# A change to a kernel

A Trainium2 kernel in raw Bass. Each change is traced through the code before it is run; then its result is given, and at the end why.

## The inputs

From the reference program:

~~~python
kernel_name = 'mk_xattn_seq_d2_seqx_r8_a4de69'
~~~

The reference program's inputs, by name, type and shape:

~~~text
x: float32 [4, 256, 256]
ctx_1024: float32 [4, 512, 128]
mask_BxS2_bk0: bool [4, 512]
L0_xattn_W_mem: float32 [256, 128]
L0_xattn_W_gate: float32 [256, 512]
L0_xattn_b_gate: float32 [256]
L0_xattn_norm_w: float32 [256]
L1_xattn_ln_q_g: float32 [256]
L1_xattn_ln_q_b: float32 [256]
L1_xattn_Wq: float32 [256, 1024]
L1_xattn_Wkv: float32 [128, 2048]
L1_xattn_Wo: float32 [1024, 256]
L1_xattn_attn_gate: float32 [1]
L1_xattn_ln_ff_g: float32 [256]
L1_xattn_ln_ff_b: float32 [256]
L1_xattn_W1: float32 [256, 1024]
L1_xattn_W2: float32 [1024, 256]
L1_xattn_ff_gate: float32 [1]
~~~

## The kernel

This version passes the check below. Parts that the changes do not touch are left out, as marked.

~~~python
from contextlib import ExitStack
import concourse.bass as bass
from concourse import mybir
F32 = mybir.dt.float32
F32R = mybir.dt.float32r
BF16 = mybir.dt.bfloat16
U8 = mybir.dt.uint8
I32 = mybir.dt.int32
ALU = mybir.AluOpType
ACT = mybir.ActivationFunctionType
AX_X = mybir.AxisListType.X
P = 128
BANK = 512
HI, LO = 0, 1
MASKED = -(2.0 ** 100)
RMS_EPS = 1e-6
LN_EPS = 1e-5
def gated_attention_block(nc, x, ctx_in, mask, w_mem, w_gate, b_gate, norm_w, lnq_g, lnq_b, wq, wkv, wo,
                          attn_gate, lnf_g, lnf_b, w1, w2, ff_gate, out):
    B, N, D = x.shape
    M, E = ctx_in.shape[1:]
    INNER = wq.shape[1]
    FF = w1.shape[1]
    DH = 64
    H = INNER // DH
    T = N // P
    KT = M // P
    K = D // P
    PAIRS = H // 2
    FM = FF // P
    HOT = KT - 1
    assert (T, KT, K, DH * 2, D, E) == (2, 4, 2, P, 2 * P, P)
    def prologue():
        yield ("xT", 0)
        yield ("ctxT", 0)
        yield ("weights",)
        yield ("y", 0)
        yield ("scores", "ctx", 0, 0)
        yield ("exp", "ctx", 0, 0)
        for b in range(1, B):
            yield ("ctxT", b)
        yield ("norm", "ctx", 0, 0)
        yield ("spread", "ctx", 0, 0)
        yield ("qbias",)
        yield ("u", 0)
        yield ("gate", 0)
        yield ("fuse", 0)
        yield ("rms", 0)
        yield ("splitq",)
        yield ("ln1", 0)
        yield ("hbias",)
        for pair in range(PAIRS):
            yield ("k", "hot", pair)
        yield ("xhat", 0)
        yield ("xhT", 0)
        for s in range(KT):
            yield ("v", "hot", s, 0)
            yield ("v", "hot", s, 1)
        yield ("q", 0, 0)
        yield ("splito",)
    def body(nt):
        units = 4 * nt
        held = None
        def finish(between=()):
            if held:
                yield ("spread", *held)
            yield from between
            if held:
                if held[0] == "ctx":
                    yield ("u", held[1])
                else:
                    yield ("av", *held[1:])
                    if (held[2] + 1) % nt == 0:
                        yield ("wo", held[1], held[2] // nt)
                        if held[2] == units - 1:
                            yield ("ln2", held[1])
        for b in range(B):
            more = b + 1 < B
            if nt > 1:
                yield from finish()
                held = None
                for pair in range(PAIRS):
                    yield ("k", b, pair)
                for s in range(KT):
                    yield ("v", b, s, 0)
                    yield ("v", b, s, 1)
            for u in range(units):
                yield ("scores", "head", b, u)
                fill = [("exp", "head", b, u)]
                if u % nt == nt - 1 and u // nt < 3:
                    fill.append(("q", b, u // nt + 1))
                if more:
                    fill += {0: [("xT", b + 1), ("y", b + 1)], 2: [("gate", b + 1), ("fuse", b + 1)],
                             3: [("rms", b + 1)]}.get(u, [])
                else:
                    fill += {0: [("x2hat", 0), ("h2T", 0, 0)], 1: [("x2hat", 1), ("h2T", 0, 1)]}.get(u, [])
                if not more and u == 3 * nt:
                    fill.append(("split1",))
                yield from finish(fill)
                if more and u == 3:
                    yield ("ln1", b + 1)
                yield ("norm", "head", b, u)
                held = ("head", b, u)
                if more and u == 0:
                    yield ("scores", "ctx", b + 1, 0)
                    yield from finish([("exp", "ctx", b + 1, 0)])
                    yield ("norm", "ctx", b + 1, 0)
                    held = ("ctx", b + 1, 0)
            if more:
                yield ("xhat", b + 1)
                yield ("xhT", b + 1)
                yield ("q", b + 1, 0)
        yield from finish()
        yield ("split2",)
        yield ("x2hat", 2)
        for m in range(FM):
            yield ("ff1", 0, m)
        yield ("h2T", 1, 0)
        yield ("x2hat", 3)
        yield ("ff2", 0, 0)
        yield ("h2T", 1, 1)
        for i in range(1, 2 * T):
            yield ("ff2", 0, i)
        for m in range(FM):
            yield ("ff1", 1, m)
        for i in range(2 * T):
            yield ("ff2", 1, i)
    with ExitStack() as stack:
        def sb(name, shape, dt=F32):
            return stack.enter_context(nc.sbuf_tensor(name, shape, dt))
        def sem(name):
            return stack.enter_context(nc.semaphore(name))
        def psum(name, shape):
            return stack.enter_context(nc.psum_tensor(name, shape, F32))
# ... lines 135 to 137 left out
        mask_u8 = sb("mask_u8", [1, B * M], U8)
        mask_bias = sb("mask_bias", [1, B * M], BF16)
        tile_any = sb("tile_any", [1, B * KT])
        flag_work = sb("flag_work", [1, 4 * B])
        short_flag = sb("short_flag", [1, 1], I32)
# ... lines 143 to 145 left out
        wmem_sb = sb("wmem_sb", [P, K, E])
# ... lines 147 to 150 left out
        bgate_row = sb("bgate_row", [1, D])
        normw_sb = sb("normw_sb", [P, D])
        lncol = sb("lncol", [P, 4, K])
        gates = sb("gates", [P, 4])
        q_scale = sb("q_scale", [P, K])
# ... lines 156 to 160 left out
        wkv_sb = sb("wkv_sb", [P, 2 * INNER])
# ... lines 162 to 165 left out
        xhat = sb("xhat", [P, T, D])
# ... lines 167 to 175 left out
        ve2 = sb("ve2", [P, B, T])
        rstd2 = sb("rstd2", [P, B, T])
        q_sb = sb("q_sb", [P, PAIRS, N])
        RING = 4
# ... lines 180 to 182 left out
        expd = sb("expd", [P, RING, BANK])
        probs = sb("probs", [P, RING, BANK])
# ... lines 185 to 188 left out
        xT = l0_region[:, 0:512].rearrange("p (k n) -> p k n", k=K)
# ... lines 190 to 192 left out
        kv_start = nc.sbuf_base
        k_split = sb("k_split", [P, PAIRS, KT, 2, P])
        v_sb = sb("v_sb", [P, KT, INNER])
        w2_pair = nc.alloc_sbuf_tensor_at("w2_pair", [P, 2, FM, D], F32R, offset=kv_start)
        gelu_pair = nc.alloc_sbuf_tensor_at("gelu_pair", [P, 2, FM, 2 * N], F32R, offset=kv_start + 16384)
        h2T_pair = nc.alloc_sbuf_tensor_at("h2T_pair", [P, 2, K, 2 * N], F32R, offset=l0_start)
        bank = [psum(f"bank{i}", [P, BANK]) for i in range(8)]
        GEN, PROJ, SC, SPREAD, CONTEXT = bank[0:2], bank[2], bank[3:5], bank[5:7], bank[7]
# ... lines 201 to 206 left out
        w_in = {n: sem(f"{n}_in") for n in ("mask", "wmem", "wgate", "bgate", "normw", "lncol", "gates", "wkv",
                                            "wq", "wo", "w1", "w2")}
        const_ready = sem("const_ready")
        flag_ready = sem("flag_ready")
# ... lines 211 to 214 left out
        pe = {k: sem(f"pe_{k}") for k in ("xT", "ctxT", "gatew", "gatem", "qbias", "hbias", "y", "scores", "spread",
                                          "u", "gate", "xhT", "k", "v", "q", "av", "wo", "h2T", "ff1", "ff2")}
        act = {k: sem(f"act_{k}") for k in ("xT", "y", "exp", "spread", "u", "tanh", "square", "xhT", "k", "v", "o",
                                            "h2T", "gelu", "geluhi", "wsplit", "gatew")}
        dve = {k: sem(f"dve_{k}") for k in ("ctxT", "gatew", "gatem", "qbias", "hbias", "negmax", "rcp", "spread",
                                            "gated", "ms", "ve", "xhat", "xhT", "k", "v", "q", "o", "wo",
                                            "ve2", "x2hat", "h2T", "gelu", "out", "wsplit", "mask")}
        pool = {k: sem(f"pool_{k}") for k in ("rms", "rstd", "probs", "rstd2", "wsplit")}
        PRO = list(prologue())
        plans = {nt: PRO + list(body(nt)) for nt in (1, KT)}
        def counts(nt):
            seen, place = {}, {}
            for st in plans[nt]:
                seen[st[0]] = seen.get(st[0], 0) + 1
                place[st] = seen[st[0]]
            return place
        class Path:
            def __init__(self, nt):
                self.nt = nt
                self.plan = plans[nt]
                self.at = counts(nt)
                self.units = 4 * nt
                self.heads = 4 // nt
                self.general = []
                for st in self.plan:
                    n = {"xT": 1, "ctxT": 1, "weights": 4, "qbias": 1, "y": 1, "u": 1, "gate": 2, "xhT": 1, "k": 1,
                         "v": 1, "q": 1, "hbias": 1, "h2T": 1, "ff1": 1, "ff2": 1}.get(st[0], 0)
                    self.general += [(st, i) for i in range(n)]
                self.use = {key: n for n, key in enumerate(self.general)}
            def bank(self, st, i=0):
                return GEN[self.use[(st, i)] % len(GEN)]
            def bank_free(self, st, i=0):
                n = self.use[(st, i)] - len(GEN)
                if n < 0:
                    return []
                old, j = self.general[n]
                c = self.at[old]
                return {
                    "xT": [(act["xT"], c)], "ctxT": [(dve["ctxT"], c)],
                    "weights": [[(dve["gatew"], 1)], [(dve["gatew"], 2)], [(act["gatew"], 1)],
                                [(dve["gatem"], 1)]][j] if old[0] == "weights" else None,
                    "qbias": [(dve["qbias"], 1)], "hbias": [(dve["hbias"], 1)],
                    "y": [(act["y"], c)], "u": [(act["u"], c)], "gate": [(dve["gated"], T * (c - 1) + j + 1)],
                    "xhT": [(dve["xhT"], c)], "k": [(dve["k"], c), (act["k"], c)],
                    "v": [(act["v"], (c + 1) // 2)] if c % 2 else [(dve["v"], c // 2)],
                    "q": [(dve["q"], c)], "h2T": [(dve["h2T"], c)],
                    "ff1": [(act["gelu"], c)], "ff2": [(dve["out"], c)],
                }[old[0]]
            def score_no(self, kind, b, u, t):
                return T * (self.at[("scores", kind, b, u)] - 1) + t
            def last_unit(self, pair):
                return (2 * pair + 1) // self.heads
            def quads(self, b, u):
                return 4 * b + (u + 1) // self.nt
            def keys_of(self, b):
                return "hot" if self.nt == 1 else b
        paths = {nt: Path(nt) for nt in (1, KT)}
        def split_matmul(bank_ap, lhs, rhs, start, stop):
            for n, (a, c) in enumerate(((HI, HI), (HI, LO), (LO, HI))):
                last = nc.tensor.matmul(bank_ap, lhs(a), rhs(c), start=start and n == 0, stop=stop and n == 2)
            return last
        def spread_to(eng, path, st, t):
            kind, b, u = st[1:]
            if kind == "ctx":
                if b:
                    eng.wait_ge(pe["u"], b)
                return ctx_probsT[:, :, t * P:(t + 1) * P]
            unit = b * path.units + u
            if unit >= 2:
                eng.wait_ge(pe["av"], unit - 1)
            return probsT[:, unit % 2, :, t * P:(t + 1) * P]
        block = stack.enter_context(nc.Block())
        @block.sync
        def _(sp):
            def load(dst, src, s):
                sp.dma_start(dst, src).then_inc(s, 16)
            def load_x(b):
                load(x_sb[:, b * T:(b + 1) * T, :], x[b].rearrange("(t p) d -> p t d", p=P), x_in[b])
            def load_ctx(b):
                load(ctx_sb[:, b * KT:(b + 1) * KT, :], ctx_in[b].rearrange("(t p) e -> p t e", p=P), ctx_in_sem[b])
            load_x(0)
            load_ctx(0)
            load(wmem_sb[:, :, :], w_mem.rearrange("(p k) e -> p k e", k=K), w_in["wmem"])
            load(wgate_sb[:, :, :], w_gate.rearrange("(k p) f -> p k f", p=P), w_in["wgate"])
            load(mask_u8[:, :], mask.rearrange("(a b) m -> a (b m)", a=1), w_in["mask"])
            load(bgate_row[:, :], b_gate.rearrange("(a d) -> a d", a=1), w_in["bgate"])
            load(stage[:, :].rearrange("p (k n) -> p k n", k=K), wq.rearrange("(p k) n -> p k n", k=K), w_in["wq"])
            for b in range(1, B):
                load_ctx(b)
            load(w1_sb[:, :, :], w1.rearrange("(p k) n -> p k n", k=K), w_in["w1"])
            load(wkv_sb[:, :], wkv, w_in["wkv"])
            for b in range(1, B):
                load_x(b)
            sp.wait_ge(act["wsplit"], 1)
            sp.wait_ge(dve["wsplit"], 1)
            sp.wait_ge(pe["qbias"], 1)
            load(stage[:, :].rearrange("p (i n) -> p i n", n=D), wo.rearrange("(i p) n -> p i n", p=P), w_in["wo"])
            sp.wait_ge(act["wsplit"], 2)
            sp.wait_ge(pool["wsplit"], 1)
            load(stage[:, :].rearrange("p (i n) -> p i n", n=D), w2.rearrange("(i p) n -> p i n", p=P), w_in["w2"])
            for b in range(B):
# ... lines 316 to 331 left out
            def run(path, plan):
                for st in plan:
                    c = path.at[st]
                    if st[0] == "norm":
                        for t in range(T):
                            n = path.score_no(*st[1:], t)
                            r, hb = n % RING, (path.heads if st[1] == "head" else 1)
                            gp.wait_ge(dve["rcp"], n + 1)
                            if n >= RING:
                                gp.wait_ge(pe["spread"], n - RING + 1)
                            nc.gpsimd.tensor_tensor(
                                probs[:, r, :].rearrange("p (h k) -> p h k", h=hb),
                                expd[:, r, :].rearrange("p (h k) -> p h k", h=hb),
                                row_rcp[:, r, 0:hb].rearrange("p (h k) -> p h k", k=1).to_broadcast([P, hb, BANK // hb]),
                                ALU.mult).then_inc(pool["probs"], 1)
                    elif st[0] == "rms":
                        gp.wait_ge(dve["ms"], c)
                        if c > 1:
                            gp.wait_ge(dve["ve"], c - 1)
                        nc.gpsimd.tensor_tensor(rms_r[:, :], ms[:, :], half_pow[:, :], ALU.pow).then_inc(pool["rms"], 1)
                    elif st[0] == "ln1":
                        gp.wait_ge(dve["ve"], c)
                        if c > 1:
                            gp.wait_ge(dve["xhat"], c - 1)
                        nc.gpsimd.tensor_tensor(rstd[:, :], ve[:, :], half_pow[:, :], ALU.pow).then_inc(pool["rstd"], 1)
                    elif st[0] == "ln2":
                        gp.wait_ge(dve["ve2"], c)
                        nc.gpsimd.tensor_tensor(rstd2[:, st[1], :], ve2[:, st[1], :], half_pow[:, :], ALU.pow
                                                ).then_inc(pool["rstd2"], 1)
                    elif st[0] == "splito":
                        gp.wait_ge(act["wsplit"], 2)
                        nc.gpsimd.tensor_tensor(wo_pair[:, LO, :], stage[:, :], wo_pair[:, HI, :].bitcast(F32),
                                                ALU.subtract).then_inc(pool["wsplit"], 1)
# ... lines 365 to 373 left out
        def _(sc):
            with nc.allow_non_contiguous_dma(reason="single values"):
                sc.dma_start(gates[:, 0:1], attn_gate.rearrange("(a c) -> a c", a=1).to_broadcast([P, 1])
                             ).then_inc(w_in["gates"], 16)
                sc.dma_start(gates[:, 1:2], ff_gate.rearrange("(a c) -> a c", a=1).to_broadcast([P, 1])
                             ).then_inc(w_in["gates"], 16)
            sc.dma_start(normw_sb[:, :], norm_w.rearrange("(a d) -> a d", a=1).to_broadcast([P, D])
                         ).then_inc(w_in["normw"], 16)
            for i, v in enumerate((lnq_g, lnq_b, lnf_g, lnf_b)):
                sc.dma_start(lncol[:, i, :], v.rearrange("(p k) -> p k", k=K)).then_inc(w_in["lncol"], 16)
            def run(path, plan):
                for st in plan:
                    kind, c = st[0], path.at[st]
                    if kind == "xT":
                        b = st[1]
                        sc.wait_ge(pe["xT"], c)
                        if b:
                            sc.wait_ge(pe["gate"], T * b)
                        nc.scalar.copy(xT, path.bank(st)[:, :].rearrange("p (k n) -> p k n", k=K)
                                       ).then_inc(act["xT"], 1)
                    elif kind == "weights":
                        sc.wait_ge(pe["gatew"], 3)
                        nc.scalar.copy(gate_mem[:, D:2 * D].rearrange("e (p k) -> e k p", k=K),
                                       path.bank(st, 2)[:, 0:D].rearrange("e (k p) -> e k p", k=K)
                                       ).then_inc(act["gatew"], 1)
                        sc.wait_ge(w_in["gates"], 32)
                        nc.scalar.activation(gates[:, 2:4], gates[:, 0:2], ACT.Tanh).then_inc(gates_ready, 1)
                    elif kind == "y":
                        sc.wait_ge(pe["y"], c)
                        if c > 1:
                            sc.wait_ge(pe["scores"], path.score_no("ctx", st[1] - 1, 0, T - 1) + 1)
                        nc.scalar.activation(yT, path.bank(st)[:, 0:N], ACT.Copy, scale=D ** -0.5
                                             ).then_inc(act["y"], 1)
                    elif kind == "exp":
                        for t in range(T):
# ... lines 409 to 411 left out
                            if n >= RING:
                                sc.wait_ge(pool["probs"], n - RING + 1)
                            w = BANK // hb
                            for h in range(hb):
                                last = nc.scalar.activation(
                                    expd[:, r, h * w:(h + 1) * w], SC[n % 2][:, h * w:(h + 1) * w], ACT.Exp,
                                    bias=neg_max[:, r, h:h + 1], accum_out=row_sum[:, r, h:h + 1])
                            last.then_inc(act["exp"], 1)
                    elif kind == "spread":
                        n = path.score_no(*st[1:], 0)
# ... lines 422 to 456 left out
                    elif kind == "v" and st[3] == 0:
                        sc.wait_ge(pe["v"], c)
                        if c > 2 * KT:
                            sc.wait_ge(act["v"], (c + 1) // 2 - KT)
                        nc.scalar.copy(v_sb[:, st[2], 0:BANK], path.bank(st)[:, :]).then_inc(act["v"], 1)
                    elif kind == "av":
                        b, u = st[1:]
                        if (u + 1) % path.nt == 0:
                            g = path.quads(b, u)
                            sc.wait_ge(pe["av"], c)
                            if g > 2:
                                sc.wait_ge(pe["wo"], g - 2)
                            nc.scalar.copy(oT_pair[:, HI, (g - 1) % 2, :, :],
                                           CONTEXT[:, :].rearrange("p (j n) -> p j n", j=2)).then_inc(act["o"], 1)
                    elif kind == "splitq":
                        sc.wait_ge(w_in["wq"], 16)
                        sc.wait_ge(dve["mask"], 2)
                        for k in range(K):
                            last = nc.scalar.activation(wq_p[:, HI, k, :], wq_raw[:, k, :], ACT.Copy,
                                                        scale=q_scale[:, k:k + 1])
                        last.then_inc(act["wsplit"], 1)
                    elif kind == "splito":
                        sc.wait_ge(w_in["wo"], 16)
                        nc.scalar.copy(wo_pair[:, HI, :], stage[:, :]).then_inc(act["wsplit"], 1)
                    elif kind == "split1":
                        sc.wait_ge(w_in["w1"], 16)
                        sc.wait_ge(pe["q"], path.at[("q", B - 1, 3)])
                        for k in range(K):
                            last = nc.scalar.activation(w1_p[:, HI, k, :], w1_sb[:, k, :], ACT.Copy,
                                                        scale=lncol[:, 2, k:k + 1])
                        last.then_inc(act["wsplit"], 1)
                    elif kind == "split2":
                        sc.wait_ge(w_in["w2"], 16)
                        sc.wait_ge(pe["scores"], path.score_no("head", B - 1, path.units - 1, T - 1) + 1)
                        nc.scalar.copy(w2_pair[:, HI, :, :], stage[:, :].rearrange("p (i n) -> p i n", n=D)
                                       ).then_inc(act["wsplit"], 1)
                    elif kind == "h2T":
                        f, half = st[1:]
                        sc.wait_ge(pe["h2T"], c)
                        if f:
                            sc.wait_ge(pe["ff1"], FM * f)
                        else:
                            sc.wait_ge(pe["gate"], T * B)
                        nc.scalar.copy(h2T_pair[:, HI, :, half * N:(half + 1) * N],
                                       path.bank(st)[:, :].rearrange("p (k n) -> p k n", k=K)
                                       ).then_inc(act["h2T"], 1)
                    elif kind == "ff1":
                        f, m = st[1:]
                        sc.wait_ge(pe["ff1"], c)
                        if c == 1:
                            sc.wait_ge(dve["hbias"], 1)
                            sc.wait_ge(pool["probs"], T * path.at[("scores", "head", B - 1, path.units - 1)])
                            sc.wait_ge(pe["av"], path.at[("av", B - 1, path.units - 1)])
                        if c > RING:
                            sc.wait_ge(dve["gelu"], c - RING)
                        nc.scalar.activation(expd[:, (c - 1) % RING, :], path.bank(st)[:, :], ACT.Gelu,
                                             bias=h_bias[:, m:m + 1]).then_inc(act["gelu"], 1)
                        if f:
                            sc.wait_ge(pe["ff2"], 2 * T * f)
                        sc.wait_ge(act["gelu"], c)
                        nc.scalar.copy(gelu_pair[:, HI, m, :], expd[:, (c - 1) % RING, :]).then_inc(act["geluhi"], 1)
            run(paths[1], PRO)
            sc.wait_ge(flag_ready, 1)
            short = sc.value_load(short_flag[0:1, 0:1], min_val=0, max_val=1)
            with sc.If(short == 1):
# ... lines 522 to 525 left out
        def _(ve_):
            def chain(ins):
                flag_count[0] += 1
                ins.then_inc(flag_step, 1)
                ve_.wait_ge(flag_step, flag_count[0])
            flag_count = [0]
            def norm_stats(tiles, dst, b_tiles):
                for i, t in enumerate(tiles):
                    last = nc.vector.bn_stats(stats[:, i, :], x_sb[:, t, :])
                chain(last)
                for i, t in enumerate(tiles):
                    last = nc.vector.bn_aggr(dst[:, b_tiles + i, :], stats[:, i, :])
                chain(last)
            def run(path, plan):
                for st in plan:
# ... lines 541 to 548 left out
                                                  ).then_inc(dve["gatew"], 1)
                        ve_.wait_ge(pe["gatem"], 1)
                        nc.vector.tensor_copy(gate_mem[:, 0:D], path.bank(st, 3)[:, 0:D]).then_inc(dve["gatem"], 1)
                    elif kind == "qbias":
                        ve_.wait_ge(pe["qbias"], 1)
                        nc.vector.tensor_scalar(q_bias[:, :], path.bank(st)[:, 0:PAIRS], DH ** -0.5, None, ALU.mult
                                                ).then_inc(dve["qbias"], 1)
                    elif kind == "hbias":
                        ve_.wait_ge(pe["hbias"], 1)
                        nc.vector.tensor_copy(h_bias[:, :], path.bank(st)[:, 0:FM]).then_inc(dve["hbias"], 1)
                    elif kind == "scores":
                        for t in range(T):
                            n = path.score_no(*st[1:], t)
                            r, hb = n % RING, (path.heads if st[1] == "head" else 1)
                            ve_.wait_ge(pe["scores"], n + 1)
                            nc.vector.tensor_reduce(neg_max[:, r, 0:hb],
                                                    SC[n % 2][:, :].rearrange("p (h k) -> p h k", h=hb),
                                                    AX_X, ALU.max, negate=True).then_inc(dve["negmax"], 1)
                    elif kind == "norm":
                        for t in range(T):
                            n = path.score_no(*st[1:], t)
                            r, hb = n % RING, (path.heads if st[1] == "head" else 1)
                            ve_.wait_ge(act["exp"], n + 1)
                            nc.vector.reciprocal(row_rcp[:, r, 0:hb], row_sum[:, r, 0:hb]).then_inc(dve["rcp"], 1)
                    elif kind == "spread":
# ... lines 574 to 687 left out
                    elif kind == "x2hat":
                        b = st[1]
                        ve_.wait_ge(pool["rstd2"], path.at[("ln2", b)])
                        if c == 1:
                            ve_.wait_ge(pe["xhT"], B)
                        else:
                            ve_.wait_ge(pe["h2T"], c - 1)
                        for t in range(T):
                            last = nc.vector.tensor_scalar(xhat[:, t, :], x_sb[:, b * T + t, :],
                                                           mean_var2[:, b * T + t, 0:1], rstd2[:, b, t:t + 1],
                                                           ALU.subtract, ALU.mult)
                        last.then_inc(dve["x2hat"], 1)
                    elif kind == "h2T":
                        f, half = st[1:]
                        ve_.wait_ge(act["h2T"], c)
                        nc.vector.tensor_tensor(h2T_pair[:, LO, :, half * N:(half + 1) * N],
                                                path.bank(st)[:, :].rearrange("p (k n) -> p k n", k=K),
                                                h2T_pair[:, HI, :, half * N:(half + 1) * N].bitcast(F32),
                                                ALU.subtract).then_inc(dve["h2T"], 1)
                    elif kind == "ff1":
                        f, m = st[1:]
                        ve_.wait_ge(act["geluhi"], c)
                        nc.vector.tensor_tensor(gelu_pair[:, LO, m, :], expd[:, (c - 1) % RING, :],
                                                gelu_pair[:, HI, m, :].bitcast(F32), ALU.subtract
                                                ).then_inc(dve["gelu"], 1)
                    elif kind == "ff2":
                        f, i = st[1:]
                        tile = 2 * T * f + i
                        ve_.wait_ge(pe["ff2"], c)
                        nc.vector.scalar_tensor_tensor(
                            x_sb[:, tile, :], path.bank(st)[:, 0:D], gates[:, 3:4], x_sb[:, tile, :],
                            ALU.mult, ALU.add).then_inc(dve["out"], 1)
            ve_.wait_ge(w_in["mask"], 16)
            nc.vector.tensor_scalar(mask_bias[:, :], mask_u8[:, :], 1.0, -MASKED, ALU.subtract, ALU.mult
                                    ).then_inc(dve["mask"], 1)
            chain(nc.vector.reduce_max(tile_any[:, :], mask_u8[:, :].rearrange("a (t n) -> a t n", n=P), AX_X))
            any_v = tile_any[:, :].rearrange("a (b t) -> a b t", t=KT)
            chain(nc.vector.reduce_max(flag_work[:, 0:B], any_v[:, :, 0:HOT], AX_X))
            chain(nc.vector.tensor_scalar(flag_work[:, B:2 * B], flag_work[:, 0:B], -1.0, 1.0, ALU.mult, ALU.add))
            chain(nc.vector.tensor_tensor(flag_work[:, 2 * B:3 * B], flag_work[:, B:2 * B], any_v[:, :, HOT], ALU.mult))
            nc.vector.tensor_reduce(short_flag[:, :], flag_work[:, 2 * B:3 * B], AX_X, ALU.min).then_inc(flag_ready, 1)
            ve_.wait_ge(w_in["lncol"], 64)
            nc.vector.tensor_scalar(q_scale[:, :], lncol[:, 0, :], DH ** -0.5, None, ALU.mult).then_inc(dve["mask"], 1)
            ve_.wait_ge(dve["mask"], 2)
            run(paths[1], PRO)
            before = flag_count[0]
            ve_.wait_ge(flag_ready, 1)
            short = ve_.value_load(short_flag[0:1, 0:1], min_val=0, max_val=1)
            with ve_.If(short == 1):
# ... lines 737 to 741 left out
        def _(te):
            def free(path, st, i=0):
                for s, v in path.bank_free(st, i):
                    te.wait_ge(s, v)
            def run(path, plan):
                for st in plan:
                    kind, c = st[0], path.at[st]
                    if kind == "xT":
# ... lines 750 to 752 left out
                        for k in range(K):
                            for t in range(T):
                                last = nc.tensor.transpose(path.bank(st)[:, k * N + t * P:k * N + (t + 1) * P],
                                                           x_sb[:, b * T + t, k:D:K], ident[:, :])
                        last.then_inc(pe["xT"], 1)
                    elif kind == "ctxT":
                        b = st[1]
# ... lines 760 to 765 left out
                    elif kind == "weights":
                        te.wait_ge(w_in["wgate"], 16)
                        for i in range(2):
                            free(path, st, i)
# ... lines 770 to 772 left out
                                        path.bank(st, i)[:, k * D + dt * P:k * D + (dt + 1) * P],
                                        wgate_sb[:, dt, i * D + k:(i + 1) * D:K], ident[:, :])
                            last.then_inc(pe["gatew"], 1)
                        te.wait_ge(w_in["wmem"], 16)
                        free(path, st, 2)
                        for k in range(K):
                            last = nc.tensor.transpose(path.bank(st, 2)[:, k * P:(k + 1) * P], wmem_sb[:, k, :],
# ... lines 780 to 787 left out
                    elif kind in ("qbias", "hbias"):
                        if kind == "qbias":
                            te.wait_ge(w_in["wq"], 16)
                            te.wait_ge(w_in["lncol"], 64)
                        else:
                            te.wait_ge(w_in["w1"], 16)
                        free(path, st)
                        shift = lncol[:, 1 if kind == "qbias" else 3, :]
# ... lines 796 to 799 left out
                                                        shift[:, k:k + 1], start=k == 0, stop=k == K - 1)
                        last.then_inc(pe[kind], 1)
                    elif kind == "y":
                        te.wait_ge(act["xT"], c)
                        free(path, st)
                        for k in range(K):
                            last = nc.tensor.matmul(path.bank(st)[:, 0:N], wmem_sb[:, k, :], xT[:, k, :],
                                                    start=k == 0, stop=k == K - 1)
                        last.then_inc(pe["y"], 1)
                    elif kind == "scores":
                        what, b, u = st[1:]
                        for t in range(T):
                            n = path.score_no(what, b, u, t)
                            if n >= 2:
                                te.wait_ge(act["exp"], n - 1)
                            toks = slice(t * P, (t + 1) * P)
                            if what == "ctx":
                                if t == 0:
                                    te.wait_ge(act["y"], path.at[("y", b)])
                                    te.wait_ge(dve["ctxT"], path.at[("ctxT", b)])
                                last = nc.tensor.matmul(SC[n % 2][:, :], yT[:, toks], ctxT[:, b, :],
                                                        start=True, stop=True)
# ... lines 822 to 966 left out
                    elif kind == "ff1":
                        f, m = st[1:]
                        if m == 0:
                            te.wait_ge(dve["h2T"], 2 * (f + 1))
                            if f == 0:
                                te.wait_ge(dve["wsplit"], 2)
                        free(path, st)
                        for k in range(K):
                            last = split_matmul(path.bank(st)[:, :], lambda a: w1_p[:, a, k, m * P:(m + 1) * P],
                                                lambda a: h2T_pair[:, a, k, :], k == 0, k == K - 1)
                        last.then_inc(pe["ff1"], 1)
                    elif kind == "ff2":
                        f, i = st[1:]
                        toks = slice(i * P, (i + 1) * P)
                        if i == 0 and f == 0:
                            te.wait_ge(dve["wsplit"], 3)
                        free(path, st)
                        for m in range(FM):
                            if i == 0:
                                te.wait_ge(dve["gelu"], FM * f + m + 1)
                            last = split_matmul(path.bank(st)[:, 0:D], lambda a: gelu_pair[:, a, m, toks],
                                                lambda a: w2_pair[:, a, m, :], m == 0, m == FM - 1)
                        last.then_inc(pe["ff2"], 1)
            te.wait_ge(const_ready, 3)
            run(paths[1], PRO)
            te.wait_ge(flag_ready, 1)
            te.wait_ge(dve["mask"], 1)
            short = te.value_load(short_flag[0:1, 0:1], min_val=0, max_val=1)
            with te.If(short == 1):
# ... lines 996 to 998 left out
_INS = ['x', 'ctx_1024', 'mask_BxS2_bk0', 'L0_xattn_W_mem', 'L0_xattn_W_gate', 'L0_xattn_b_gate', 'L0_xattn_norm_w',
        'L1_xattn_ln_q_g', 'L1_xattn_ln_q_b', 'L1_xattn_Wq', 'L1_xattn_Wkv', 'L1_xattn_Wo', 'L1_xattn_attn_gate',
        'L1_xattn_ln_ff_g', 'L1_xattn_ln_ff_b', 'L1_xattn_W1', 'L1_xattn_W2', 'L1_xattn_ff_gate']
def kernel(**inputs):
# ... lines 1003 to 1008 left out
    for name in _INS:
        a = _np.ascontiguousarray(inputs[name])
        arrays[f"in_{name}_dram"] = a
        args.append(nc.dram_tensor(f"in_{name}_dram", a.shape, _mybir.dt.from_np(a.dtype), kind="ExternalInput").ap())
    shape = inputs['x'].shape
    args.append(nc.dram_tensor("out_0_dram", shape, _mybir.dt.float32, kind="ExternalOutput").ap())
# ... lines 1015 to 1018 left out
~~~

## The check

Each version is built for the chip and then run in the instruction-level simulator with its race detector on. The run must end, and the outputs must be finite and agree with the reference within bounds. A version can fail by a data race, a semaphore race, a deadlock, NaN or inf, wrong values, a read of memory that it has not written, or a refusal by the build. The simulator fills memory that was never written with NaN and refuses most reads of bytes that still belong to an earlier tile.

## Change 1, to the kernel above

~~~diff
--- before.py
+++ after.py
@@ -32,94 +32,122 @@
     assert (T, KT, K, DH * 2, D, E) == (2, 4, 2, P, 2 * P, P)
     def prologue():
         yield ("xT", 0)
+        yield ("y", 0)
         yield ("ctxT", 0)
-        yield ("weights",)
-        yield ("y", 0)
         yield ("scores", "ctx", 0, 0)
         yield ("exp", "ctx", 0, 0)
+        yield ("norm", "ctx", 0, 0)
+        yield ("weights",)
         for b in range(1, B):
             yield ("ctxT", b)
-        yield ("norm", "ctx", 0, 0)
         yield ("spread", "ctx", 0, 0)
-        yield ("qbias",)
+        yield ("k", "hot", 0)
+        yield ("k", "hot", 1)
         yield ("u", 0)
+        yield ("k", "hot", 2)
+        yield ("k", "hot", 3)
         yield ("gate", 0)
         yield ("fuse", 0)
         yield ("rms", 0)
+        yield ("k", "hot", 4)
+        yield ("k", "hot", 5)
+        yield ("ln1", 0)
+        yield ("xT", 1)
+        yield ("mask",)
+        yield ("k", "hot", 6)
+        yield ("k", "hot", 7)
         yield ("splitq",)
-        yield ("ln1", 0)
-        yield ("hbias",)
-        for pair in range(PAIRS):
-            yield ("k", "hot", pair)
         yield ("xhat", 0)
+        yield ("y", 1)
         yield ("xhT", 0)
+        yield ("scores", "ctx", 1, 0)
+        yield ("exp", "ctx", 1, 0)
+        yield ("qbias",)
+        yield ("q", 0, 0)
+        yield ("norm", "ctx", 1, 0)
         for s in range(KT):
             yield ("v", "hot", s, 0)
             yield ("v", "hot", s, 1)
-        yield ("q", 0, 0)
         yield ("splito",)
     def body(nt):
         units = 4 * nt
+        def between(b, slot):
+            more = b + 1 < B
+            if slot == 0:
+                before = [("spread", "ctx", b + 1, 0)] if more else [("x2hat", 0)]
+                before.append(("q", b, 1))
+                after = [("u", b + 1)] if more else [("h2T", 0, 0), ("q", b, 2)]
+            elif slot == 1:
+                before = [("gate", b + 1)] if more else [("q", b, 3), ("x2hat", 1)]
+                after = [("fuse", b + 1), ("q", b, 2), ("rms", b + 1)] if more else [("h2T", 0, 1), ("split1",)]
+            elif slot == 2:
+                before = [("ln1", b + 1), ("q", b, 3)] if more else [("hbias",)]
+                after = [("xhat", b + 1)] if more else []
+                if b + 2 < B:
+                    after += [("xT", b + 2), ("y", b + 2)]
+            else:
+                before = [("xhT", b + 1)] if more else []
+                after = [("q", b + 1, 0)] if more else []
+                if b + 2 < B:
+                    after = [("scores", "ctx", b + 2, 0), ("exp", "ctx", b + 2, 0), ("norm", "ctx", b + 2, 0)] + after
+            return before, after
         held = None
-        def finish(between=()):
-            if held:
-                yield ("spread", *held)
-            yield from between
-            if held:
-                if held[0] == "ctx":
-                    yield ("u", held[1])
-                else:
-                    yield ("av", *held[1:])
-                    if (held[2] + 1) % nt == 0:
-                        yield ("wo", held[1], held[2] // nt)
-                        if held[2] == units - 1:
-                            yield ("ln2", held[1])
+        owed = None
+        def use():
+            yield ("av", *held)
         for b in range(B):
-            more = b + 1 < B
             if nt > 1:
-                yield from finish()
-                held = None
+                if held:
+                    yield ("spread", "head", *held)
+                    if owed:
+                        yield ("wo", *owed)
+                    yield from use()
+                    owed, held = (held[0], held[1] // nt), None
                 for pair in range(PAIRS):
                     yield ("k", b, pair)
                 for s in range(KT):
                     yield ("v", b, s, 0)
                     yield ("v", b, s, 1)
             for u in range(units):
+                slot = u // nt
+                before, after = between(b, slot) if u % nt == nt - 1 else ([], [])
+                if held:
+                    yield ("spread", "head", *held)
                 yield ("scores", "head", b, u)
-                fill = [("exp", "head", b, u)]
-                if u % nt == nt - 1 and u // nt < 3:
-                    fill.append(("q", b, u // nt + 1))
-                if more:
-                    fill += {0: [("xT", b + 1), ("y", b + 1)], 2: [("gate", b + 1), ("fuse", b + 1)],
-                             3: [("rms", b + 1)]}.get(u, [])
-                else:
-                    fill += {0: [("x2hat", 0), ("h2T", 0, 0)], 1: [("x2hat", 1), ("h2T", 0, 1)]}.get(u, [])
-                if not more and u == 3 * nt:
-                    fill.append(("split1",))
-                yield from finish(fill)
-                if more and u == 3:
-                    yield ("ln1", b + 1)
+                yield ("exp", "head", b, u)
+                projected, owed = owed, None
+                if projected:
+                    yield ("wo", *projected)
+                yield from before
                 yield ("norm", "head", b, u)
-                held = ("head", b, u)
-                if more and u == 0:
-                    yield ("scores", "ctx", b + 1, 0)
-                    yield from finish([("exp", "ctx", b + 1, 0)])
-                    yield ("norm", "ctx", b + 1, 0)
-                    held = ("ctx", b + 1, 0)
-            if more:
-                yield ("xhat", b + 1)
-                yield ("xhT", b + 1)
-                yield ("q", b + 1, 0)
-        yield from finish()
+                if held:
+                    yield from use()
+                    if (held[1] + 1) % nt == 0:
+                        owed = (held[0], held[1] // nt)
+                if projected and projected[1] == 3:
+                    yield ("ln2", projected[0])
+                yield from after
+                held = (b, u)
+        yield ("ff1", 0, 0)
+        yield ("spread", "head", *held)
+        if owed:
+            yield ("wo", *owed)
+        yield ("ff1", 0, 1)
+        yield from use()
+        yield ("ff1", 0, 2)
         yield ("split2",)
+        yield ("ff1", 0, 3)
+        yield ("wo", B - 1, 3)
+        yield ("ln2", B - 1)
+        for m in range(4, FM):
+            yield ("ff1", 0, m)
         yield ("x2hat", 2)
-        for m in range(FM):
-            yield ("ff1", 0, m)
+        yield ("ff2", 0, 0)
         yield ("h2T", 1, 0)
         yield ("x2hat", 3)
-        yield ("ff2", 0, 0)
+        yield ("ff2", 0, 1)
         yield ("h2T", 1, 1)
-        for i in range(1, 2 * T):
+        for i in range(2, 2 * T):
             yield ("ff2", 0, i)
         for m in range(FM):
             yield ("ff1", 1, m)
@@ -194,7 +222,7 @@
         k_split = sb("k_split", [P, PAIRS, KT, 2, P])
         v_sb = sb("v_sb", [P, KT, INNER])
         w2_pair = nc.alloc_sbuf_tensor_at("w2_pair", [P, 2, FM, D], F32R, offset=kv_start)
-        gelu_pair = nc.alloc_sbuf_tensor_at("gelu_pair", [P, 2, FM, 2 * N], F32R, offset=kv_start + 16384)
+        gelu_pair = nc.alloc_sbuf_tensor_at("gelu_pair", [P, FM, 2, 2 * N], F32R, offset=kv_start + 16384)
         h2T_pair = nc.alloc_sbuf_tensor_at("h2T_pair", [P, 2, K, 2 * N], F32R, offset=l0_start)
         bank = [psum(f"bank{i}", [P, BANK]) for i in range(8)]
         GEN, PROJ, SC, SPREAD, CONTEXT = bank[0:2], bank[2], bank[3:5], bank[5:7], bank[7]
@@ -218,7 +246,7 @@
                                             "h2T", "gelu", "geluhi", "wsplit", "gatew")}
         dve = {k: sem(f"dve_{k}") for k in ("ctxT", "gatew", "gatem", "qbias", "hbias", "negmax", "rcp", "spread",
                                             "gated", "ms", "ve", "xhat", "xhT", "k", "v", "q", "o", "wo",
-                                            "ve2", "x2hat", "h2T", "gelu", "out", "wsplit", "mask")}
+                                            "ve2", "x2hat", "h2T", "gelu", "out", "wsplit", "mask", "qscale")}
         pool = {k: sem(f"pool_{k}") for k in ("rms", "rstd", "probs", "rstd2", "wsplit")}
         PRO = list(prologue())
         plans = {nt: PRO + list(body(nt)) for nt in (1, KT)}
@@ -241,6 +269,8 @@
                          "v": 1, "q": 1, "hbias": 1, "h2T": 1, "ff1": 1, "ff2": 1}.get(st[0], 0)
                     self.general += [(st, i) for i in range(n)]
                 self.use = {key: n for n, key in enumerate(self.general)}
+                self.all_scores = T * sum(st[0] == "scores" for st in self.plan)
+                assert self.all_scores % RING == 0
             def bank(self, st, i=0):
                 return GEN[self.use[(st, i)] % len(GEN)]
             def bank_free(self, st, i=0):
@@ -293,18 +323,18 @@
             def load_ctx(b):
                 load(ctx_sb[:, b * KT:(b + 1) * KT, :], ctx_in[b].rearrange("(t p) e -> p t e", p=P), ctx_in_sem[b])
             load_x(0)
+            load(wmem_sb[:, :, :], w_mem.rearrange("(p k) e -> p k e", k=K), w_in["wmem"])
             load_ctx(0)
-            load(wmem_sb[:, :, :], w_mem.rearrange("(p k) e -> p k e", k=K), w_in["wmem"])
             load(wgate_sb[:, :, :], w_gate.rearrange("(k p) f -> p k f", p=P), w_in["wgate"])
+            load(bgate_row[:, :], b_gate.rearrange("(a d) -> a d", a=1), w_in["bgate"])
+            for b in range(1, B):
+                load_ctx(b)
+            load(wkv_sb[:, :], wkv, w_in["wkv"])
             load(mask_u8[:, :], mask.rearrange("(a b) m -> a (b m)", a=1), w_in["mask"])
-            load(bgate_row[:, :], b_gate.rearrange("(a d) -> a d", a=1), w_in["bgate"])
             load(stage[:, :].rearrange("p (k n) -> p k n", k=K), wq.rearrange("(p k) n -> p k n", k=K), w_in["wq"])
             for b in range(1, B):
-                load_ctx(b)
+                load_x(b)
             load(w1_sb[:, :, :], w1.rearrange("(p k) n -> p k n", k=K), w_in["w1"])
-            load(wkv_sb[:, :], wkv, w_in["wkv"])
-            for b in range(1, B):
-                load_x(b)
             sp.wait_ge(act["wsplit"], 1)
             sp.wait_ge(dve["wsplit"], 1)
             sp.wait_ge(pe["qbias"], 1)
@@ -396,6 +426,7 @@
                         nc.scalar.copy(gate_mem[:, D:2 * D].rearrange("e (p k) -> e k p", k=K),
                                        path.bank(st, 2)[:, 0:D].rearrange("e (k p) -> e k p", k=K)
                                        ).then_inc(act["gatew"], 1)
+                    elif kind == "mask":
                         sc.wait_ge(w_in["gates"], 32)
                         nc.scalar.activation(gates[:, 2:4], gates[:, 0:2], ACT.Tanh).then_inc(gates_ready, 1)
                     elif kind == "y":
@@ -470,7 +501,7 @@
                                            CONTEXT[:, :].rearrange("p (j n) -> p j n", j=2)).then_inc(act["o"], 1)
                     elif kind == "splitq":
                         sc.wait_ge(w_in["wq"], 16)
-                        sc.wait_ge(dve["mask"], 2)
+                        sc.wait_ge(dve["qscale"], 1)
                         for k in range(K):
                             last = nc.scalar.activation(wq_p[:, HI, k, :], wq_raw[:, k, :], ACT.Copy,
                                                         scale=q_scale[:, k:k + 1])
@@ -505,16 +536,20 @@
                         sc.wait_ge(pe["ff1"], c)
                         if c == 1:
                             sc.wait_ge(dve["hbias"], 1)
-                            sc.wait_ge(pool["probs"], T * path.at[("scores", "head", B - 1, path.units - 1)])
-                            sc.wait_ge(pe["av"], path.at[("av", B - 1, path.units - 1)])
                         if c > RING:
                             sc.wait_ge(dve["gelu"], c - RING)
+                        else:
+                            sc.wait_ge(pool["probs"], path.all_scores - RING + c)
                         nc.scalar.activation(expd[:, (c - 1) % RING, :], path.bank(st)[:, :], ACT.Gelu,
                                              bias=h_bias[:, m:m + 1]).then_inc(act["gelu"], 1)
                         if f:
                             sc.wait_ge(pe["ff2"], 2 * T * f)
+                        elif m == 0:
+                            sc.wait_ge(pe["scores"], path.all_scores)
+                        elif m == FM // 2:
+                            sc.wait_ge(pe["av"], path.at[("av", B - 1, path.units - 1)])
                         sc.wait_ge(act["gelu"], c)
-                        nc.scalar.copy(gelu_pair[:, HI, m, :], expd[:, (c - 1) % RING, :]).then_inc(act["geluhi"], 1)
+                        nc.scalar.copy(gelu_pair[:, m, HI, :], expd[:, (c - 1) % RING, :]).then_inc(act["geluhi"], 1)
             run(paths[1], PRO)
             sc.wait_ge(flag_ready, 1)
             short = sc.value_load(short_flag[0:1, 0:1], min_val=0, max_val=1)
@@ -549,6 +584,16 @@
                                                   ).then_inc(dve["gatew"], 1)
                         ve_.wait_ge(pe["gatem"], 1)
                         nc.vector.tensor_copy(gate_mem[:, 0:D], path.bank(st, 3)[:, 0:D]).then_inc(dve["gatem"], 1)
+                    elif kind == "mask":
+                        ve_.wait_ge(w_in["mask"], 16)
+                        nc.vector.tensor_scalar(mask_bias[:, :], mask_u8[:, :], 1.0, -MASKED, ALU.subtract, ALU.mult
+                                                ).then_inc(dve["mask"], 1)
+                        chain(nc.vector.reduce_max(tile_any[:, :], mask_u8[:, :].rearrange("a (t n) -> a t n", n=P), AX_X))
+                        any_v = tile_any[:, :].rearrange("a (b t) -> a b t", t=KT)
+                        chain(nc.vector.reduce_max(flag_work[:, 0:B], any_v[:, :, 0:HOT], AX_X))
+                        chain(nc.vector.tensor_scalar(flag_work[:, B:2 * B], flag_work[:, 0:B], -1.0, 1.0, ALU.mult, ALU.add))
+                        chain(nc.vector.tensor_tensor(flag_work[:, 2 * B:3 * B], flag_work[:, B:2 * B], any_v[:, :, HOT], ALU.mult))
+                        nc.vector.tensor_reduce(short_flag[:, :], flag_work[:, 2 * B:3 * B], AX_X, ALU.min).then_inc(flag_ready, 1)
                     elif kind == "qbias":
                         ve_.wait_ge(pe["qbias"], 1)
                         nc.vector.tensor_scalar(q_bias[:, :], path.bank(st)[:, 0:PAIRS], DH ** -0.5, None, ALU.mult
@@ -707,8 +752,8 @@
                     elif kind == "ff1":
                         f, m = st[1:]
                         ve_.wait_ge(act["geluhi"], c)
-                        nc.vector.tensor_tensor(gelu_pair[:, LO, m, :], expd[:, (c - 1) % RING, :],
-                                                gelu_pair[:, HI, m, :].bitcast(F32), ALU.subtract
+                        nc.vector.tensor_tensor(gelu_pair[:, m, LO, :], expd[:, (c - 1) % RING, :],
+                                                gelu_pair[:, m, HI, :].bitcast(F32), ALU.subtract
                                                 ).then_inc(dve["gelu"], 1)
                     elif kind == "ff2":
                         f, i = st[1:]
@@ -717,18 +762,9 @@
                         nc.vector.scalar_tensor_tensor(
                             x_sb[:, tile, :], path.bank(st)[:, 0:D], gates[:, 3:4], x_sb[:, tile, :],
                             ALU.mult, ALU.add).then_inc(dve["out"], 1)
-            ve_.wait_ge(w_in["mask"], 16)
-            nc.vector.tensor_scalar(mask_bias[:, :], mask_u8[:, :], 1.0, -MASKED, ALU.subtract, ALU.mult
-                                    ).then_inc(dve["mask"], 1)
-            chain(nc.vector.reduce_max(tile_any[:, :], mask_u8[:, :].rearrange("a (t n) -> a t n", n=P), AX_X))
-            any_v = tile_any[:, :].rearrange("a (b t) -> a b t", t=KT)
-            chain(nc.vector.reduce_max(flag_work[:, 0:B], any_v[:, :, 0:HOT], AX_X))
-            chain(nc.vector.tensor_scalar(flag_work[:, B:2 * B], flag_work[:, 0:B], -1.0, 1.0, ALU.mult, ALU.add))
-            chain(nc.vector.tensor_tensor(flag_work[:, 2 * B:3 * B], flag_work[:, B:2 * B], any_v[:, :, HOT], ALU.mult))
-            nc.vector.tensor_reduce(short_flag[:, :], flag_work[:, 2 * B:3 * B], AX_X, ALU.min).then_inc(flag_ready, 1)
             ve_.wait_ge(w_in["lncol"], 64)
-            nc.vector.tensor_scalar(q_scale[:, :], lncol[:, 0, :], DH ** -0.5, None, ALU.mult).then_inc(dve["mask"], 1)
-            ve_.wait_ge(dve["mask"], 2)
+            nc.vector.tensor_scalar(q_scale[:, :], lncol[:, 0, :], DH ** -0.5, None, ALU.mult).then_inc(dve["qscale"], 1)
+            ve_.wait_ge(dve["qscale"], 1)
             run(paths[1], PRO)
             before = flag_count[0]
             ve_.wait_ge(flag_ready, 1)
@@ -773,7 +809,6 @@
                                         path.bank(st, i)[:, k * D + dt * P:k * D + (dt + 1) * P],
                                         wgate_sb[:, dt, i * D + k:(i + 1) * D:K], ident[:, :])
                             last.then_inc(pe["gatew"], 1)
-                        te.wait_ge(w_in["wmem"], 16)
                         free(path, st, 2)
                         for k in range(K):
                             last = nc.tensor.transpose(path.bank(st, 2)[:, k * P:(k + 1) * P], wmem_sb[:, k, :],
@@ -800,6 +835,8 @@
                                                         shift[:, k:k + 1], start=k == 0, stop=k == K - 1)
                         last.then_inc(pe[kind], 1)
                     elif kind == "y":
+                        if c == 1:
+                            te.wait_ge(w_in["wmem"], 16)
                         te.wait_ge(act["xT"], c)
                         free(path, st)
                         for k in range(K):
@@ -984,7 +1021,7 @@
                         for m in range(FM):
                             if i == 0:
                                 te.wait_ge(dve["gelu"], FM * f + m + 1)
-                            last = split_matmul(path.bank(st)[:, 0:D], lambda a: gelu_pair[:, a, m, toks],
+                            last = split_matmul(path.bank(st)[:, 0:D], lambda a: gelu_pair[:, m, a, toks],
                                                 lambda a: w2_pair[:, a, m, :], m == 0, m == FM - 1)
                         last.then_inc(pe["ff2"], 1)
             te.wait_ge(const_ready, 3)
~~~

### Trace

1. Diff inventory, in order.
 - `prologue`: `y` moves ahead of `ctxT`, norm ctx 0 ahead of `weights`. `k hot` is scattered, ctx 1 is started, `qbias` moves after `xhT 0` and `q 0 0` ahead of the v steps. A `mask` step is new, and `hbias` leaves.
 - `body`: `between`, `owed` and `use` set a new order of spread, scores, wo, av; `ff1 0 0..3` overlap the last attention unit.
 - `gelu_pair` becomes [P, FM, 2, 512]; ACT, DVE and PE indices follow.
 - New semaphore `dve["qscale"]`; new `all_scores` with an assertion.
 - Sync load order. Tanh and mask arithmetic move to `mask`. `ff1` waits are rewritten. The wmem wait moves from `weights` to `y`.

2. Constants. `x2hat` runs 0..3, so B=4. v is written in two 512 halves, so INNER=1024 and PAIRS=8. `stage` holds K*1024=2048 values, and w2 fills it with FM*256, so FM=8. `all_scores` is 2*(4+16)=40 for nt=1 and 2*(4+64)=136 for nt=4; both are 0 mod 4, so the assertion holds.

3. Does `gelu_pair` in its new layout meet live K or V? `k_split` is 8*4*2*128*4=32768 bytes, then `v_sb` 16384. `w2_pair` takes bytes 0..16383. Each m of `gelu_pair` is 2*512*4=4096 bytes from 16384, so m=0..3 lie on the second half of `k_split` and m=4..7 on `v_sb`. The m=0 copy waits `pe["scores"]` for `all_scores`; the m=4 copy waits `pe["av"]` for the last unit. DVE writes LO only after `act["geluhi"]`. PE reads `gelu_pair[:, m, a, toks]`. Layout and waits agree.

4. Does Gelu overwrite an `expd` slot that GpSimd still reads? For nt=1, c=1 writes slot 0, last held by score 36. `wait_ge(pool["probs"], 37)` means score 36 is finished. c=4 waits 40 for score 39. c=5 waits `dve["gelu"]` 1. Closed.

5. Ring order, nt=1. Scores run ctx0 (0,1), ctx1 (2,3), h00 (4,5), h01 (6,7), h02, h03 (10,11), ctx2 (12,13), h10 (14,15). Spreads run ctx0, then ctx1 in `before` of slot 0, h00, h01, h02, h03, ctx2, h10. Same order. Norm of 6 needs `pe["spread"]` 3, which is ctx1, earlier in the plan. Norm of 12 needs 9, h02, spread at the start of u=3. Norm of 14 needs 11, h03, spread at the start of b=1. exp 14 needs probs 11. No wait points forward.

6. Ring order, nt=4. `between` is used only when `u % nt == nt - 1`, so spread ctx1 appears at u=3. Spreads are then ctx0, h0, h1, h2, ctx1, while scores are ctx0, ctx1, h0, h1, h2. Norm of h1 (n=6) waits `pe["spread"]` 3, which in this plan's order is h0's first spread, while ctx1's probabilities in slot 2 have not been spread. This plan is faulty if executed. It sits after `short == 1` is tested; the mask is not printed, so which branch runs is not shown. The `hot` prologue and `HOT = KT - 1` suggest that drawn masks live in the last tile. The fault is conditional.

7. x and context chain, nt=1. `xT 1` follows `gate 0`; ACT waits `pe["gate"]` 2. `xT 2` at b=0 slot 2 follows `gate 1` at slot 1. `y 1` waits ctx 0 scores, already in the plan. `spread_to` for ctx 1 waits `pe["u"]` 1. `rms 1` follows xhat 0, `ln1 1` follows it, `xhat 1` next, and `xhT 1` comes after q(0,3). All references are backward.

8. q order. Unit u needs quad u: q(0,0) in the prologue, q(0,1) slot 0, q(0,2) after slot 1, q(0,3) before slot 3, q(1,0) after slot 3. The last batch gives q(3,1), q(3,2), then q(3,3) in slot 1, before `split1`, which waits for q(3,3). Closed.

9. wo deferral. av of quad g is followed one unit later by wo g, before av g+1. ACT waits `pe["wo"]` g-2: backward. wo(0,3) and `ln2 0` come at b=1 u=1; `x2hat 0` is at b=3. The tail has av(3,3), wo(3,3), `ln2 3`, then x2hat 2. Every wo occurs once. `x2hat 3` waits `pe["h2T"]` 3, from `h2T 1 0`, which is earlier.

10. Weights. The split order stays splitq, splito, split1, split2, so the wsplit counts 1..4 on ACT still mean the same. Sync loads wo after `pe["qbias"]` 1 and both first splits; none waits for the wo load. w2 loads after `pool["wsplit"]` 1. `split2` waits for the last score. `hbias` now follows `split1`; ACT's split1 reads `w1_sb` and writes `w1_p`, and ACT waits `dve["hbias"]` 1 before Gelu. DVE's half of split1 is left out.

11. Moved waits. y is first at c=1 with the wmem wait; `weights` reads wmem later on the same PE queue, so it is covered. `q_scale` signals `dve["qscale"]`; ACT and DVE wait for 1. `dve["mask"]` now reaches 1; PE still waits 1 and `flag_ready` before the branch, so `mask_bias` is ready. `chain` inside `run(paths[1], PRO)` counts before `before = flag_count[0]`, so the count stays consistent. The reduce's inputs are chained.

12. Is `q_bias` ordered? DVE `qbias` is now directly before DVE `q 0 0`. The Trainium skill's Vector page warns that a same-engine read after write needs a semaphore; queue order is not enough. GEN use runs xhT, qbias, q, so PE's `free` for q waits on xhT, not on `dve["qbias"]`. In the old plan later GEN uses had waited for it. Whether the DVE q branch waits on `dve["qbias"]` is left out (run). The risk stays open.

13. GEN recycling. xT, y, ctxT, ctxT-free, `weights` 0..3: `free(weights,0)` waits `act["y"]` 1, and every kind has a `bank_free` entry. `mask` takes no bank. ff1 0 0..3 alternate with wo and av, which do not use GEN. ff2(0,0) needs `dve["gelu"]` 1..8, all earlier, and `h2T 1 0` waits `pe["ff1"]` 8 on ACT, earlier too.

14. Weighing. On the short plan every printed wait is backward and each reused slot is guarded. The riskiest new access is the `gelu_pair` m=0 write over `k_split`, closed by `sc.wait_ge(pe["scores"], path.all_scores)`. Open are the unprinted `q_bias` ordering (a race) and the nt=4 plan if the mask selects it. A pass is the likelier forecast.

Verdict before the run: it passes the check (chance of passing: 69 in 100).

### Result

The version passed the check.

## Why change 1 passed

A near version failed with a data race:

~~~text
RaceCondition: Single-core race (core 0)
READ(wmem_sb) without proper synchronization with prior op WRITE(wmem_sb) that updates wmem_in to 16, but this READ only waited on wmem_in >= 0. The prior op is SDMA packets on HWDGE queue of SP (qSPDynamicHW) engines 0,1,2,3,4,5,6,7,8,9,10,11,12,13,14,15 (#1 on engine 0).
Prior Instruction I-56 :  SP DMACopy out=[dt.float32@wmem_sb_set:[[256, 128], [1, 256]]] in=[dt.float32@in_L0_xattn_W_mem_dram_set:[[256, 128], [1, 256]]] queue=qSPDynamicHW mode=Copy oob_is_err=True cce_op=AluOpType.bypass single_packet=False ant_dge_precooked=True  update:S[wmem_in]+=16
[cut]
~~~

From that version to this one:

~~~diff
--- before.py
+++ after.py
@@ -810,5 +810,4 @@
                                         wgate_sb[:, dt, i * D + k:(i + 1) * D:K], ident[:, :])
                             last.then_inc(pe["gatew"], 1)
-                        te.wait_ge(w_in["wmem"], 16)
                         free(path, st, 2)
                         for k in range(K):
@@ -837,4 +836,6 @@
                         last.then_inc(pe[kind], 1)
                     elif kind == "y":
+                        if c == 1:
+                            te.wait_ge(w_in["wmem"], 16)
                         te.wait_ge(act["xT"], c)
                         free(path, st)
~~~

The change moves `yield ("y", 0)` ahead of `yield ("weights",)`, so the first TensorE read of `wmem_sb` is now the `y` matmul, which takes `wmem_sb[:, k, :]` as an operand. That matmul also waits for `act["xT"]`, but this shows only that `x_sb` arrived and was transposed. The DMA page says that DMAs on one queue are not ordered and that only the full completion count shows the data has landed. Loading `w_mem` earlier therefore proves nothing.

The line that keeps it right is `te.wait_ge(w_in["wmem"], 16)` under `if c == 1:` in `y`. The `weights` transposes and later `y` steps follow it in TensorE's program, so one wait covers them.

The near version kept that wait in `weights`, behind the new first reader. Its message names a READ of `wmem_sb` that "only waited on wmem_in >= 0", against the SP copy I-56 that raises `wmem_in` to 16. The message does not print the reader; it is likely the first `y` matmul. In the kernel before the change, `weights` came before `y`, and its wait protected both. The deciding rule, that only the full completion count shows the data has landed, comes from the DMA page and the message agrees.

On a chip. No chip run of this version is shown, and a pass in the simulator leaves that open.

The trace in hindsight. The forecast was right. Step 11 decided it: `y` is first, holds the wmem wait at c=1, and covers `weights` on the same engine. Step 14 nevertheless ranked the `gelu_pair` write as riskiest.

Step 12's doubt about `q_bias` rested on left-out lines; the pass settles it for the simulated run only. Step 10 left DVE's half of `split1` unread for the same reason.

Step 6's mismatch of orders is still in the passing version's nt=4 plan: ctx1 takes scores 2 and 3, ahead of h0's 4 and 5, but is spread only at u=3. Which branch ran is not printed, and its guess about the mask stays a guess. The pass does not clear that plan.

To carry over. When a plan is reordered, find the new first reader of every DMA-loaded buffer on each engine and check that the wait for that load's full count stands before it, on that engine or on one whose later signal it waits for, since a wait left in a step that now runs later protects nothing earlier.
